# A change to a kernel

A Trainium2 kernel in Tile for eight cores. Each change is traced through the code before it is run; then its result is given, and at the end why.

## The inputs

From the reference program:

~~~python
kernel_name = 'mk_perceiver_d1_seqx_r2_4ba89f'
~~~

The reference program's inputs, by name, type and shape, before any split over the cores:

~~~text
x: bfloat16 [2, 512, 512]
ctx_1024: bfloat16 [2, 8192, 512]
L0_attn_Wq: bfloat16 [512, 512]
L0_attn_Wkv: bfloat16 [512, 128]
L0_attn_Wo: bfloat16 [512, 512]
L0_attn_norm_w: bfloat16 [512]
L0_attn_norm_b: bfloat16 [512]
L0_attn_out_norm_w: bfloat16 [512]
L0_attn_out_norm_b: bfloat16 [512]
L0_ffn_router_w: bfloat16 [8, 512]
L0_ffn_w_gate: bfloat16 [8, 1024, 512]
L0_ffn_w_up: bfloat16 [8, 1024, 512]
L0_ffn_w_down: bfloat16 [8, 512, 1024]
~~~

## The kernel

This version passes the check below.

~~~python
from contextlib import ExitStack
import concourse.bass as bass
from concourse import mybir
F32 = mybir.dt.float32
F16 = mybir.dt.float16
BF16 = mybir.dt.bfloat16
U32 = mybir.dt.uint32
ACT = mybir.ActivationFunctionType
ALU = mybir.AluOpType
AX = mybir.AxisListType
GROUPS = [list(range(8))]
EPS = 1e-5
NF = 8
WAIT = {"PE": 0, "DVE": 0, "ACT": 0, "POOL": 0, "SP": 0.0}
class View:
    def __init__(self, tile, region=None, n=0, chain=()):
        self.tile, self.region, self.n, self.chain = tile, region, n, chain
    def __getitem__(self, idx):
        if self.region is not None:
            return View(self.tile, self.region, self.n, self.chain + (("__getitem__", (idx,), {}),))
        idx = idx if isinstance(idx, tuple) else (idx,)
        region, n = [], 1
        for d, size in enumerate(self.tile.shape):
            i = idx[d] if d < len(idx) else slice(None)
            r = range(size)[i] if isinstance(i, slice) else range(i, i + 1)
            region.append((r[0], r[-1] + 1))
            if d:
                n *= len(r)
        return View(self.tile, region, n, (("__getitem__", (idx,), {}),))
    def __getattr__(self, name):
        if name.startswith("__"):
            raise AttributeError(name)
        def call(*a, **k):
            n = self.n
            if name == "broadcast_to":
                n = 1
                for v in a[0][1:]:
                    n *= v
            return View(self.tile, self.region, n, self.chain + ((name, a, k),))
        return call
    def real(self):
        v = self.tile.get()
        for name, a, k in self.chain:
            v = getattr(v, name)(*a, **k)
        return v
class LazyTile:
    def __init__(self, pool, shape, dtype, name, bufs, tag):
        self.pool, self.shape, self.dtype, self.name, self.bufs, self.tag = pool, list(shape), dtype, name, bufs, tag
        self.handle, self.log, self.ops = None, [], []
    def get(self):
        if self.handle is None:
            kw = {} if self.bufs is None else {"bufs": self.bufs}
            self.handle = self.pool.pool.tile(self.shape, self.dtype, name=self.name, **kw)
        return self.handle
class LazyPool:
    def __init__(self, prog, pool, bufs, psum=False):
        self.prog, self.pool, self.bufs, self.psum, self.tags = prog, pool, bufs, psum, {}
    def tile(self, shape, dtype, name, bufs=None):
        t = LazyTile(self, shape, dtype, name, bufs, self.tags.setdefault(name, []))
        t.line = t.tag
        if self.psum and name in ("r", "m"):
            t.line = self.tags.setdefault((name, self.prog.lane), [])
            t.line.append(t)
        t.limit = bufs or self.bufs
        t.tag.append(t)
        return View(t)
class Op:
    def __init__(self, eng, fn, dur, group, after=0.0):
        self.eng, self.fn, self.dur, self.group, self.after = eng, fn, dur, group, after
        self.preds, self.tiles, self.alts = {}, [], [(eng, fn, dur, None)]
def is16(v):
    return v.tile.dtype in (BF16, F16) and not v.tile.pool.psum
class Prog:
    def __init__(self):
        self.ops, self.group, self.lane = [], 0, 0
    def add(self, eng, fn, dur, reads, writes, after=0.0):
        op = Op(eng, fn, dur, self.group, after)
        i = len(self.ops)
        for v, w in [(v, False) for v in reads] + [(v, True) for v in writes]:
            t = v.tile
            region = None if t.pool.psum else v.region
            for region2, w2, j in t.log:
                if (w or w2) and j != i and (region is None or all(a < d and c < b for (a, b), (c, d) in zip(region, region2))):
                    op.preds[j] = max(op.preds.get(j, 0.0), 1.0 if w and not w2 and self.ops[j].after else 0.0)
            t.log.append((region, w, i))
            if not t.ops or t.ops[-1] != i:
                t.ops.append(i)
            if t not in op.tiles:
                op.tiles.append(t)
        self.ops.append(op)
        return op
    def order(self):
        ops = self.ops
        succ = [[] for _ in ops]
        for i, op in enumerate(ops):
            for j in op.preds:
                succ[j].append(i)
        path = [0.0] * len(ops)
        for i in range(len(ops) - 1, -1, -1):
            path[i] = ops[i].dur + ops[i].after + max([path[k] + 0.15 for k in succ[i]], default=0.0)
        key = [(op.group, -path[i], i) for i, op in enumerate(ops)]
        left = [len(op.preds) for op in ops]
        ready_at = [0.0] * len(ops)
        pend = {e: set() for e in ("PE", "DVE", "ACT", "POOL", "SP")}
        for i, op in enumerate(ops):
            if not left[i]:
                for alt in op.alts:
                    pend[alt[0]].add(i)
        free = dict.fromkeys(pend, 9.0)
        free["SP"] = 9.8
        done, start, table = 0, [None] * len(ops), None
        opened, live, seen, fin = {}, {}, {}, {}
        sp_next = [i for i, op in enumerate(ops) if op.eng == "SP"][::-1]
        while done < len(ops):
            best = None
            for e, cand in pend.items():
                picks = []
                for i in cand:
                    op = ops[i]
                    if e == "SP" and i != sp_next[-1]:
                        continue
                    t0 = max(ready_at[i], free[e])
                    ok = True
                    for t in op.tiles:
                        if t.handle is None and id(t) not in opened:
                            tag = id(t.tag)
                            if t.line[seen.get(id(t.line), 0)] is not t or len(live.setdefault(tag, set())) >= t.limit:
                                ok = False
                                break
                            t0 = max(t0, fin.get(tag, 0.0))
                    if not ok:
                        continue
                    if e == "ACT" and op.alts[0][3] not in (None, table):
                        t0 += 1.28
                    if len(op.alts) > 1:
                        ends = {n: max(t0 if n == e else ready_at[i], free[n]) + d for n, _, d, _ in op.alts}
                        if min(ends, key=ends.get) != e:
                            continue
                    picks.append((t0, key[i], i, e))
                if not picks:
                    continue
                pick = min(picks)
                end = pick[0] + next(alt[2] for alt in ops[pick[2]].alts if alt[0] == e)
                soon = [p for p in picks if p[1] < pick[1] and p[0] - pick[0] < WAIT[e] * (end - p[0])]
                if soon:
                    pick = min(soon, key=lambda p: p[1])
                if best is None or pick[0] < best[0]:
                    best = pick
            t0, _, i, e = best
            op = ops[i]
            op.eng, op.fn, op.dur, op_table = next(alt for alt in op.alts if alt[0] == e)
            for t in op.tiles:
                if id(t) not in opened:
                    tag = id(t.tag)
                    opened[id(t)] = True
                    seen[id(t.line)] = seen.get(id(t.line), 0) + 1
                    live.setdefault(tag, set()).add(id(t))
            dur = op.dur
            table = op_table or table
            start[i] = t0
            free[op.eng] = t0 + dur
            end = t0 + dur
            for alt in op.alts:
                pend[alt[0]].discard(i)
            if op.eng == "SP":
                sp_next.pop()
            for k in succ[i]:
                o = ops[k]
                lat = op.after or (0.0 if op.eng == o.eng == "PE" else 0.13 if op.eng == o.eng else 0.18)
                if o.preds[i]:
                    lat = o.preds[i]
                ready_at[k] = max(ready_at[k], end + lat)
                left[k] -= 1
                if not left[k]:
                    for alt in o.alts:
                        pend[alt[0]].add(k)
            for t in op.tiles:
                t.count = getattr(t, "count", len(t.ops)) - 1
                if t.count == 0:
                    tag = id(t.tag)
                    live[tag].discard(id(t))
                    fin[tag] = max(fin.get(tag, 0.0), end + 0.18)
            done += 1
        self.start = start
        return sorted(range(len(ops)), key=lambda i: (start[i], i))
    def issue(self):
        for i in self.order():
            self.ops[i].fn()
def views(x):
    return [v for v in x if isinstance(v, View)]
def real(x):
    return x.real() if isinstance(x, View) else x
class Engine:
    def __init__(self, prog, name, eng):
        self.prog, self.name, self.eng = prog, name, eng
    def plan(self, m, *a, **k):
        outs = views([a[0]] if a else []) + views([k[x] for x in ("out", "accum_out") if x in k])
        ins_ = views(a[1:]) + views([v for n, v in k.items() if n not in ("out", "accum_out")])
        n, table = outs[0].n, None
        if self.name == "PE":
            dur = max(0.035, max(n, 1) * 0.00051)
        elif self.name == "DVE":
            if m in ("tensor_reduce", "bn_stats", "max", "max_index"):
                n = max(v.n for v in ins_)
            fast = all(is16(v) for v in outs + [v for v in ins_ if v.n > 1])
            if m in ("tensor_copy", "tensor_scalar"):
                rate = 0.25 if fast else 0.5 if all(v.tile.dtype in (BF16, F16) for v in outs + ins_) else 1.0
            elif m == "tensor_tensor":
                rate = 0.5 if fast else 1.0
            else:
                rate = 1.0
            dur = 0.07 + n * 0.00104 * rate + (0.06 if m == "scalar_tensor_tensor" else 0.0)
            if m == "tensor_scalar" and ins_[0].tile.pool.psum:
                dur += 0.07
        elif self.name == "ACT":
            dur = 0.045 + n * 0.0009 + (0.09 if "accum_out" in k else 0.0)
            if m == "activation":
                f = k["func"]
                if not isinstance(k.get("scale", 1.0), float) and n < 128:
                    dur = 0.29
                table = "gelu" if f == ACT.Gelu_apprx_tanh else "exp" if f in (ACT.Exp, ACT.Tanh) else None
        elif k.get("op") == ALU.pow:
            dur = 0.35 + 0.16 * n
        else:
            dur = 0.03 + n * (0.0009 if m == "memset" else 0.0021)
        eng = self.eng
        def fn():
            getattr(eng, m)(*[real(x) for x in a], **{n_: real(v) for n_, v in k.items()})
        return (self.name, fn, dur, table), ins_, outs
    def __getattr__(self, m):
        if m.startswith("__"):
            raise AttributeError(m)
        return lambda *a, **k: either(self.prog, self.plan(m, *a, **k))
def either(prog, *plans):
    op = prog.add(*plans[0][0][:1], None, 0.0, *plans[0][1:])
    op.alts = [p[0] for p in plans]
    op.dur = min(p[0][2] for p in plans)
    return op
def input_shard_spec():
    al = ("core_a", "core_b", "hbm")
    return {
        "ctx_1024": (None, al, None),
        "L0_ffn_w_gate": (None, al, None),
        "L0_ffn_w_up": (None, al, None),
        "L0_ffn_w_down": (None, None, al),
    }
def kernel(tc, ins, outs):
    nc = tc.nc
    x, ctx = ins["x"], ins["ctx_1024"]
    out = outs[0]
    prog = Prog()
    pe, dve, act, pool = (Engine(prog, n, e) for n, e in
                          (("PE", nc.tensor), ("DVE", nc.vector), ("ACT", nc.scalar), ("POOL", nc.gpsimd)))
    with (
        tc.sbuf_pool(name="cst", bufs=1) as cst_,
        tc.sbuf_pool(name="wk", bufs=2) as wk_,
        tc.sbuf_pool(name="sm", bufs=2) as sm_,
        tc.psum_pool(name="ps", bufs=1) as ps_,
    ):
        cst, wk, sm = LazyPool(prog, cst_, 1), LazyPool(prog, wk_, 2), LazyPool(prog, sm_, 2)
        ps = LazyPool(prog, ps_, 1, psum=True)
        def copy(out, in_):
            either(prog, act.plan("copy", out=out, in_=in_), dve.plan("tensor_copy", out=out, in_=in_))
        def sbuf_tt(**k):
            either(prog, dve.plan("tensor_tensor", **k), pool.plan("tensor_tensor", **k))
        def load(out, in_, us, transpose=False, late=1.3):
            f = nc.sync.dma_start_transpose if transpose else nc.sync.dma_start
            return prog.add("SP", lambda: f(out=real(out), in_=real(in_)), us, [], [out], after=late)
        crossed = []
        def send(dst, src, sem, us, **how):
            def fn():
                c = cc[0]
                inc = c.remote_dma_broadcast_einops(dst.real(), src.real(), remote_sem=S[sem], **how)
                c.wait_inc(S[sem], inc, acquire=[dst.real()])
            op = prog.add("POOL", fn, 0.06, [src], [dst], after=us + (2.0 if sem < 4 else 1.1))
            op.preds[opened[0]] = 0.0
            return op
        def send_all(parts, sem, us):
            def fn():
                c = cc[0]
                inc = sum(c.remote_dma_broadcast_einops(d.real(), v.real(), remote_sem=S[sem], **how) for d, v, how in parts)
                c.wait_inc(S[sem], inc, acquire=[d.real() for d, _, _ in parts])
            op = prog.add("POOL", fn, 0.1, [v for _, v, _ in parts], [d for d, _, _ in parts], after=us + 1.1)
            op.preds[opened[0]] = 0.0
        def G():
            return ps.tile([128, 512], F32, name="g", bufs=3)
        def PO():
            return ps.tile([128, 512], F32, name="po", bufs=2)
        def RT(shape=(128, 512), dt=F32):
            return ps.tile(list(shape), dt, name="r", bufs=2)
        def MT(shape=(128, 512), dt=F32):
            return ps.tile(list(shape), dt, name="m", bufs=1)
        xn = [cst.tile([128, 4, 512], BF16, name=f"xn{b}") for b in range(2)]
        cn = [[cst.tile([128, 4, 512], BF16, name=f"cn{b}{c}") for c in range(2)] for b in range(2)]
        ctxT = [[cst.tile([128, 4, 512], BF16, name=f"ctxT{c}" if b == 0 else f"ctxT1{c}") for c in range(2)] for b in range(2)]
        for k in range(4):
            load(xn[0][:, k, :], x[0, k * 128:(k + 1) * 128, :], 0.39)
        xs = cst.tile([128, 512], BF16, name="xs")
        transposes = []
        pid = []
        def load_own(b):
            def fn():
                if not pid:
                    pid.append(nc.sync.partition_id())
                nc.sync.dma_start(out=xs[0:64].real(), in_=x[b, bass.ds(pid[0] * 64, 64), :])
            prog.add("SP", fn, 0.4, [], [xs[0:64]], after=1.5)
        def load_ctxT(b, c):
            transposes.append(load(ctxT[b][c][:], ctx[b, c * 512:(c + 1) * 512, :], 1.87, True))
        def load_cn(b, c):
            load(cn[b][c][:], ctx[b, c * 512:(c + 1) * 512, :].rearrange("(k p) d -> p k d", p=128), 1.57)
        for c in range(2):
            load_ctxT(0, c)
            load_cn(0, c)
        load(xn[1][:], x[1].rearrange("(k p) d -> p k d", p=128), 1.57)
        xT = [cst.tile([128, 4, 512], BF16, name="xT", bufs=2) for b in range(2)]
        transposes.append(load(xT[1][:], x[1], 1.87, True))
        load_ctxT(1, 0)
        load_ctxT(1, 1)
        wgT = cst.tile([128, 4, 1024], BF16, name="wgT")
        wuT = cst.tile([128, 4, 1024], BF16, name="wuT")
        for t, n, c in ((wgT, "gate", 0), (wgT, "gate", 1), (wuT, "up", 0)):
            w_ = ins["L0_ffn_w_" + n][c * 4:(c + 1) * 4].rearrange("e f d -> (e f) d")
            transposes.append(load(t[:, :, c * 512:(c + 1) * 512], w_, 1.87, True))
        warm = cst.tile([128, 512], BF16, name="warm")
        dve.memset(warm[:], 0.0)
        idb = cst.tile([128, 128], BF16, name="idb")
        idf = cst.tile([128, 128], F32, name="idf")
        for t in (idb, idf):
            pool.memset(t[:], 1.0)
            pool.affine_select(out=t[:], in_=t[:], compare_op=ALU.is_equal, fill=0.0, base=0,
                               pattern=[[-1, 128]], channel_multiplier=1)
        mhalf = cst.tile([128, 4], F32, name="mhalf")
        pool.memset(mhalf[:], -0.5)
        idh = cst.tile([128, 128], F16, name="idh")
        pool.tensor_copy(out=idh[:], in_=idf[:])
        onesh = cst.tile([128, 128], F16, name="onesh")
        pool.memset(onesh[:], 1.0)
        nw = cst.tile([128, 4], F32, name="nw")
        nb = cst.tile([128, 4], F32, name="nb")
        rwT = cst.tile([128, 4, 8], BF16, name="rwT")
        csr = cst.tile([128, 8], F32, name="csr")
        def warmup(n):
            t = G()
            for i in range(n):
                pe.matmul(t[:], warm[:, 0:128], warm[:], start=True, stop=True)
        def stats(src, eps1, mul, n):
            st = sm.tile([64, 6], F32, name="st" + n)
            dve.bn_stats(out=st[:], in_=src)
            mv = sm.tile([64, 2], F32, name="mv" + n)
            dve.bn_aggr(out=mv[:], in_=st[:])
            r = sm.tile([64, 1], F32, name="r" + n)
            dve.tensor_scalar(out=r[:], in0=mv[:, 1:2], scalar1=mul, scalar2=eps1, op0=ALU.mult, op1=ALU.add)
            pool.tensor_tensor(out=r[:], in0=r[:], in1=mhalf[0:64, 0:1], op=ALU.pow)
            return mv, r
        recv = [cst.tile([128, 4, 2, 512], BF16, name=f"recv{b}") for b in range(2)]
        kva = [cst.tile([68, 4, 8, 16], F16, name=f"kva{b}") for b in range(2)]
        vv = [cst.tile([128, 4, 64], F16, name=f"vv{b}") for b in range(2)]
        hsa = [cst.tile([128, 2, 8, 2, 64], BF16, name=f"hsa{b}") for b in range(2)]
        wba = [[recv[b][:, 2 * i:2 * i + 2].rearrange("p a h f -> p (a h f)").bitcast(F16)
                .rearrange("p (r e t) -> p r e t", r=8, e=4) for i in range(2)] for b in range(2)]
        CUT = [(0, 2), (2, 3), (3, 4)]
        yr = [[cst.tile([128, j1 - j0, 8, 64], BF16, name=f"yr{b}{i}") for i, (j0, j1) in enumerate(CUT)] for b in range(2)]
        def fsrc(b, i):
            p, a0, a1 = ((0, 0, 2), (64, 0, 1), (64, 1, 2))[i]
            return recv[b][p:p + 64, a0:a1].rearrange("p a h f -> p (a h f)").rearrange("p (r f) -> p r f", r=8)
        fa = [[fsrc(b, i) for i in range(3)] for b in range(2)]
        nmd = cst.tile([128, 4, 128], F16, name="nmd")
        pool.memset(nmd[:], 0.0)
        ones_col = cst.tile([128, 1], F16, name="ones_col")
        pool.memset(ones_col[:], 1.0)
        for b in range(2):
            pool.memset(kva[b][64:68], 1.0)
        shared = [t[:] for t in recv + vv + hsa + yr[0] + yr[1]] + [t[0:64] for t in kva]
        rbm = [cst.tile([128, 2, 512], F32, name=f"rbm{b}") for b in range(2)]
        def prep_x(b, k):
            tp = ps.tile([128, 4, 128], BF16, name="r" if k % 2 or b else "po", bufs=2)
            for j in range(4):
                pe.transpose(tp[:, j, :], xn[b][:, k, j * 128:(j + 1) * 128], idb[:])
            copy(out=xT[b][:, :, k * 128:(k + 1) * 128], in_=tp[:])
        class Rows:
            def __init__(self, b):
                self.b = b
                self.mv = cst.tile([128, 4, 2], F32, name=f"mv4{b}")
                self.rf = cst.tile([128, 2, 4], F32, name=f"rf{b}")
                self.hl = cst.tile([128, 2, 2, 4], F16, name=f"hl{b}")
            def stats(self, k):
                st = sm.tile([128, 6], F32, name=f"sta{k}", bufs=1)
                dve.bn_stats(out=st[:], in_=xn[self.b][:, k, :])
                dve.bn_aggr(out=self.mv[:, k, :], in_=st[:])
            def rstd(self, a, b):
                r = self.rf[:, 0, a:b]
                dve.tensor_scalar(out=r, in0=self.mv[:, a:b, 1], scalar1=EPS, scalar2=None, op0=ALU.add)
                pool.tensor_tensor(out=r, in0=r, in1=mhalf[:, a:b], op=ALU.pow)
            def split(self):
                dve.tensor_tensor(out=self.rf[:, 1, :], in0=self.mv[:, :, 0], in1=self.rf[:, 0, :], op=ALU.mult)
                dve.tensor_copy(out=self.hl[:, 0], in_=self.rf[:])
                dve.tensor_tensor(out=self.hl[:, 1], in0=self.rf[:], in1=self.hl[:, 0], op=ALU.subtract)
            def bc(self, s):
                pb = ps.tile([128, 512], F32, name="r", bufs=2)
                for k in range(4):
                    for i in range(2):
                        pe.matmul(pb[:, k * 128:(k + 1) * 128], self.hl[:, i, s, k:k + 1].broadcast_to((128, 128)), idh[:],
                                  start=(i == 0), stop=(i == 1))
                copy(out=rbm[self.b][:, s, :], in_=pb[:])
        cs = [cst.tile([128, NF], F32, name=f"cs{b}") for b in range(2)]
        def colsum(b, f):
            act.activation(out=warm[:], in_=cn[b][f // 4][:, f % 4, :], func=ACT.Copy, scale=-1.0, accum_out=cs[b][:, f:f + 1])
        def prep1():
            r1 = Rows(1)
            for k in range(4):
                r1.stats(k)
            r1.rstd(0, 4)
            yield 6
            r1.split()
            yield 1
            r1.bc(0)
            r1.bc(1)
            yield 1
            tp = RT((128, 2, 4), BF16)
            for i, nme in enumerate(("norm_w", "norm_b")):
                pe.transpose(tp[:, i, :], rows[nme][:], idb[:4, :4])
            dve.tensor_copy(out=nw[:], in_=tp[:, 0, :])
            dve.tensor_copy(out=nb[:], in_=tp[:, 1, :])
            yield 1
            tp = RT((128, 4, 8), BF16)
            for k in range(4):
                pe.transpose(tp[:, k, :], rw[:, k * 128:(k + 1) * 128], idb[:8, :8])
            dve.tensor_copy(out=rwT[:], in_=tp[:])
            yield 2
            pc = RT((128, 8))
            for k in range(4):
                pe.matmul(pc[:], onesh[:], rwT[:, k, :], start=(k == 0), stop=(k == 3))
            dve.tensor_copy(out=csr[:], in_=pc[:])
            yield 0
        def weight_transposes():
            n_ = 0
            for n in ("up", "down"):
                for e in range(4 if n == "up" else 0, 8):
                    tp = ps.tile([128, 4, 128], BF16, name="g", bufs=3)
                    src = wnat[n, e // 4]
                    for j in range(4):
                        pe.transpose(tp[:, j, :], src[:, e % 4, j * 128:(j + 1) * 128], idb[:])
                    if n == "down":
                        o = wdT[e // 4][:, e % 4, :].rearrange("p (f j) -> p j f", j=4)
                    else:
                        o = wuT[:, :, e * 128:(e + 1) * 128]
                    copy(out=o, in_=tp[:])
                    n_ += 1
                    if n_ % 2 == 0:
                        yield
        pgs, gelus = {}, []
        POOL_F = ()
        GROUP1 = {0: 0, 1: 3}
        def gemms(b, s0):
            hT = cst.tile([128, NF, 512], F16, name="hT", bufs=2)
            po = {}
            xs = {}
            def gemm2(k, f):
                if f == 0:
                    po[k] = PO() if b == 1 or k < 2 else MT() if k == 2 else RT()
                pe.matmul(po[k][:], hT[:, f].rearrange("p (m k) -> p k m", k=4)[:, k], cn[b][f // 4][:, f % 4, :],
                          start=(f == 0), stop=(f == NF - 1))
            def send_part(k):
                pt = wk.tile([128, 2, 512], BF16, name=f"pt{k}", bufs=1)
                copy(out=pt[:, 0], in_=po[k][:])
                dve.tensor_tensor(out=pt[:, 1], in0=po[k][:], in1=pt[:, 0], op=ALU.subtract)
                send(recv[b][:, k], pt[:], s0 + k, 0.73, rearrange="R (S p) h f -> S (R p) h f")
            def scale(f, pg):
                u = wk.tile([128, 512], F32, name="u", bufs=4)
                dve.tensor_tensor(out=u[:], in0=pg[:], in1=rbm[b][:, 0, :], op=ALU.mult)
                xs[f] = u
            def act_mul(f):
                xx = wk.tile([128, 512], F16, name="xx", bufs=4)
                g = wk.tile([128, 512], F16, name="g", bufs=4)
                kw = dict(out=xx[:], in0=rbm[b][:, 1, :], scalar=cs[b][:, f:f + 1], in1=xs.pop(f)[:], op0=ALU.mult, op1=ALU.add)
                if b == 1 and f in POOL_F:
                    mc = wk.tile([128, 512], F32, name="th", bufs=2)
                    act.activation(out=mc[:], in_=rbm[b][:, 1, :], func=ACT.Identity, scale=cs[b][:, f:f + 1])
                    pool.tensor_tensor(out=xx[:], in0=kw["in1"], in1=mc[:], op=ALU.add)
                else:
                    dve.scalar_tensor_tensor(**kw)
                act.activation(out=g[:], in_=xx[:], func=ACT.Gelu_apprx_tanh)
                gelus.append(len(prog.ops) - 1)
                sbuf_tt(out=hT[:, f, :], in0=g[:], in1=xx[:], op=ALU.mult)
            def gemm1(b, f):
                pg = G()
                for k in range(4):
                    pe.matmul(pg[:], ctxT[b][f // 4][:, k, (f % 4) * 128:(f % 4 + 1) * 128], xT[b][:, k, :],
                              start=(k == 0), stop=(k == 3))
                    if k == 1:
                        yield
                pgs[b, f] = pg
            LAG = 4
            NK = 4 if b == 0 else 2
            for f in range(NF):
                prog.group = GROUP1[b]
                if (b, f) not in pgs:
                    yield from gemm1(b, f)
                pg = pgs[b, f]
                colsum(b, f)
                scale(f, pg)
                act_mul(f)
                yield
                prog.group = (0, 3)[b]
                if f >= LAG:
                    for k in range(NK):
                        gemm2(k, f - LAG)
                        if k % 2:
                            yield
            prog.group = (0, 3)[b]
            if b == 0:
                rest = [(k, f) for f in (4, 5) for k in range(4)] + [(k, f) for k in range(4) for f in (6, 7)]
            else:
                rest = [(k, f) for f in range(NF - LAG, NF) for k in range(2)] + [(k, f) for k in range(2, 4) for f in range(NF)]
            for i, (k, f) in enumerate(rest):
                gemm2(k, f)
                if f == NF - 1:
                    send_part(k)
                if i % 2 == 1:
                    yield
        def wide(t, k):
            return t[:, k:k + 2].rearrange("p a t -> p (a t)")
        x2 = [cst.tile([64, 512], F32, name=f"x2{b}") for b in range(2)]
        z0 = cst.tile([128, 512], F16, name="z0")
        hs = cst.tile([128, 512], BF16, name="hs")
        dw = cst.tile([128, 8, 64], F16, name="dw")
        qTas = [cst.tile([68, 8, 64], F16, name=f"qTa{b}") for b in range(2)]
        zT = cst.tile([128, 5, 64], F16, name="zT")
        on = cst.tile([128, 5, 64], F16, name="on")
        oT = cst.tile([128, 5, 64], F16, name="oT")
        x2T = cst.tile([128, 9, 64], BF16, name="x2T")
        x2hl = cst.tile([128, 2, 512], BF16, name="x2hl")
        for t in (zT, on, oT, x2T):
            pool.memset(t[:, t.tile.shape[1] - 1, :], 0.0)
        for t in (z0, hs, dw, xs, x2hl, *qTas):
            pool.memset(t[64:t.tile.shape[0]], 0.0)
        def attention(b, s0):
            x1p = MT() if b == 0 else PO()
            for k in range(4):
                for h in range(2):
                    pe.matmul(x1p[:], sel[:, k:k + 2].rearrange("p k i a -> p (k i a)"), recv[b][:, k, h, :],
                              start=(k == 0 and h == 0), stop=False)
                if k >= 1 and k < 3:
                    yield 2
            pe.matmul(x1p[:], idb[:], xs[:], start=False, stop=True)
            mv, r = stats(x1p[0:64], EPS * EPS, 1.0 + EPS, f"b{b}")
            dve.tensor_scalar(out=z0[0:64], in0=x1p[0:64], scalar1=mv[:, 0:1], scalar2=r[:], op0=ALU.subtract, op1=ALU.mult)
            x1 = wk.tile([64, 512], F32, name="x1", bufs=1)
            copy(out=x1[:], in_=x1p[0:64])
            yield 5
            tz = RT((128, 4, 64))
            for k in range(4):
                pe.matmul(tz[:, k, :], z0[:, k * 128:(k + 1) * 128], idh[:, 0:64], start=True, stop=True)
            for k in range(4):
                either(prog, dve.plan("tensor_scalar", out=zT[:, k, :], in0=tz[:, k, :], scalar1=nw[:, k:k + 1],
                                      scalar2=nb[:, k:k + 1], op0=ALU.mult, op1=ALU.add),
                       act.plan("activation", out=zT[:, k, :], in_=tz[:, k, :], func=ACT.Identity, scale=nw[:, k:k + 1],
                                bias=nb[:, k:k + 1]))
            yield 3
            pk = MT((128, 2, 64))
            for k in range(4):
                pe.matmul(pk[:, 0, :], wkv[:, k, :], zT[:, k, :], start=(k == 0), stop=(k == 3))
            for k in range(4):
                pe.matmul(pk[:, 1, :], wide(zT, k), wkv[:, k, 64:128], start=(k == 0), stop=(k == 3))
            kk = wk.tile([64, 64], F16, name="kk", bufs=1)
            copy(out=kk[:], in_=pk[0:64, 0, :])
            vk = wk.tile([64, 64], F16, name="vk", bufs=1)
            copy(out=vk[:], in_=pk[0:64, 1, :])
            send_all([(kva[b][0:64], kk[:].rearrange("p (j t) -> p j t", j=4), dict(repeat="R p j t -> S p j R t")),
                      (vv[b][:], vk[:].rearrange_multi_partition("(j p) f -> j p f", j=4), dict(repeat="R j p f -> S (R p) j f"))],
                     s0, 0.36)
            qTa = qTas[b]
            pq = RT((128, 4, 64))
            for c in range(4):
                for k in range(4):
                    pe.matmul(pq[:, c, :], wq[:, k, c * 128:(c + 1) * 128], zT[:, k, :], start=(k == 0), stop=(k == 3))
            dve.tensor_scalar(out=qTa[0:64, 0::2, :], in0=pq[0:64], scalar1=0.125, scalar2=None, op0=ALU.mult)
            act.activation(out=qTa[0:64, 1::2, :], in_=pq[64:128], func=ACT.Copy, scale=0.125)
            xb = wk.tile([64, 512], F32, name="xb", bufs=1)
            sbuf_tt(out=xb[:], in0=x1[:], in1=onb[:], op=ALU.add)
            yield 5
            for hp in range(4):
                if hp == 2:
                    yield 2
                s = RT()
                pe.matmul(s[:], qTa[:, 2 * hp:2 * hp + 2, :].rearrange("p a t -> p (a t)"),
                          kva[b][:].rearrange("p j r t -> p (j r t)"), start=True, stop=True)
                dve.tensor_reduce(out=nmd[:, hp, 64 + hp:65 + hp], in_=s[:], axis=AX.X, op=ALU.max, negate=True)
            yield 3
            nmT = MT((128, 4, 128))
            for hp in range(4):
                pe.matmul(nmT[:, hp, :], nmd[:, hp, :], idh[:], start=True, stop=True)
            copy(out=qTa[64:68].rearrange("p (c a) t -> p c (a t)", c=4), in_=nmT[64:68])
            yield 2
            pav = MT((128, 4, 65))
            pj = []
            def scores(j):
                st = RT()
                pe.matmul(st[:], kva[b][:, j].rearrange("p r t -> p (r t)"),
                          qTa[:].rearrange("p h t -> p (h t)"), start=True, stop=True)
                p = wk.tile([128, 512], F16, name="p", bufs=4)
                act.activation(out=p[:], in_=st[:], func=ACT.Exp)
                pj.append(p)
            def av(j):
                for hp in range(4):
                    pe.matmul(pav[:, hp, 0:64], pj[j][:, hp * 128:(hp + 1) * 128], vv[b][:, j, :],
                              start=(j == 0 and hp == 0), stop=False, skip_group_check=True)
                    pe.matmul(pav[:, hp, 64:65], pj[j][:, hp * 128:(hp + 1) * 128], ones_col[:],
                              start=False, stop=(j == 3 and hp == 3), skip_group_check=True)
            scores(0)
            scores(1)
            yield 2
            scores(2)
            scores(3)
            av(0)
            yield 2
            av(1)
            av(2)
            yield 1
            av(3)
            rl = sm.tile([128, 4], F32, name="rl")
            dve.reciprocal(out=rl[:], in_=pav[:, :, 64])
            dve.tensor_tensor(out=on[:, 0:4], in0=pav[:, :, 0:64], in1=rl[:].unsqueeze(2).broadcast_to((128, 4, 64)), op=ALU.mult)
            yield 2
            to = RT((128, 4, 128))
            for hp in range(4):
                pe.matmul(to[:, hp, :], wide(on, hp), idh[:], start=True, stop=True)
            copy(out=oT[0:64, 0:4], in_=to[0:64, :, 0:64])
            copy(out=oT[64:128, 0:4], in_=to[0:64, :, 64:128])
            yield 2
            po = RT()
            for c in range(4):
                pe.matmul(po[:], wide(oT, c), wo[:, c, :], start=(c == 0), stop=(c == 3))
            mv, r = stats(po[0:64], EPS, 1.0, f"c{b}")
            t = wk.tile([64, 512], F32, name="t", bufs=1)
            dve.scalar_tensor_tensor(out=t[:], in0=po[0:64], scalar=mv[:, 0:1], in1=onw[:], op0=ALU.subtract, op1=ALU.mult)
            dve.scalar_tensor_tensor(out=x2[b][0:64], in0=t[:], scalar=r[:], in1=xb[:], op0=ALU.mult, op1=ALU.add)
            yield 4
        def router(b, s0, s1):
            copy(out=x2hl[0:64, 0], in_=x2[b][:])
            sbuf_tt(out=x2hl[0:64, 1], in0=x2[b][:], in1=x2hl[0:64, 0], op=ALU.subtract)
            th = MT((128, 8, 64))
            for h in range(2):
                for k in range(4):
                    pe.matmul(th[:, h * 4 + k, :], x2hl[:, h, k * 128:(k + 1) * 128], idb[:, 0:64], start=True, stop=True)
            mv, r = stats(x2[b][0:64], EPS, 1.0, f"d{b}")
            dve.tensor_scalar(out=hs[0:64], in0=x2[b][0:64], scalar1=mv[:, 0:1], scalar2=r[:], op0=ALU.subtract, op1=ALU.mult)
            copy(out=x2T[:, 0:8], in_=th[:])
            yield 3
            tb = RT((128, 4, 64))
            for k in range(4):
                pe.matmul(tb[:, k, :], hs[:, k * 128:(k + 1) * 128], idb[:, 0:64], start=True, stop=True)
            for i in range(2):
                hsb = wk.tile([128, 2, 64], BF16, name=f"hsb{i}", bufs=1)
                copy(out=hsb[:], in_=tb[:, 2 * i:2 * i + 2])
                send(hsa[b][:, i], hsb[:], s0 if i == 0 else s1, 0.73, repeat="R p k t -> S p R k t")
            pl = MT((128, 8))
            for k in range(8):
                pe.matmul(pl[:], wide(x2T, k), rwT[:, k % 4, :], start=(k == 0), stop=(k == 7))
            lg = sm.tile([64, 8], F32, name="lg")
            dve.scalar_tensor_tensor(out=lg[:], in0=csr[0:64], scalar=mv[:, 0:1], in1=pl[0:64], op0=ALU.mult, op1=ALU.subtract)
            dve.tensor_scalar(out=lg[:], in0=lg[:], scalar1=r[:], scalar2=-1.0, op0=ALU.mult, op1=ALU.mult)
            top = sm.tile([64, 8], F32, name="top")
            dve.max(out=top[:], in_=lg[:])
            ix = sm.tile([64, 8], U32, name="ix")
            dve.max_index(out=ix[:], in_max=top[:], in_values=lg[:])
            ixf = sm.tile([64, 2], F32, name="ixf")
            dve.tensor_copy(out=ixf[:], in_=ix[:, 0:2])
            S28 = (64, 2, 8)
            lg2 = lg[:].unsqueeze(1).broadcast_to(S28)
            tm2 = top[:, 0:2].unsqueeze(2).broadcast_to(S28)
            oh = sm.tile([64, 2, 8], F32, name="oh")
            dve.tensor_tensor(out=oh[:], in0=iota8[0:64].unsqueeze(1).broadcast_to(S28),
                              in1=ixf[:].unsqueeze(2).broadcast_to(S28), op=ALU.is_equal)
            d = sm.tile([64, 2, 8], F32, name="d")
            dve.tensor_tensor(out=d[:], in0=lg2, in1=tm2, op=ALU.subtract)
            e = sm.tile([64, 2, 8], F32, name="e")
            dve.tensor_scalar(out=e[:], in0=d[:], scalar1=0.0, scalar2=None, op0=ALU.min)
            act.activation(out=e[:], in_=e[:], func=ACT.Exp)
            fa_ = sm.tile([64, 2, 8], F32, name="fa_")
            dve.scalar_tensor_tensor(out=fa_[:], in0=lg2, scalar=-1.0, in1=tm2, op0=ALU.mult, op1=ALU.max)
            kp = sm.tile([64, 2, 8], F32, name="kp")
            dve.scalar_tensor_tensor(out=kp[:], in0=fa_[:], scalar=-0.02, in1=d[:], op0=ALU.mult, op1=ALU.is_le)
            dve.scalar_tensor_tensor(out=kp[:, 1], in0=oh[:, 0], scalar=1.0, in1=kp[:, 1], op0=ALU.is_lt, op1=ALU.mult)
            dve.tensor_tensor(out=e[:], in0=e[:], in1=kp[:], op=ALU.mult)
            sg = sm.tile([64, 2], F32, name="sg")
            dve.tensor_reduce(out=sg[:], in_=e[:], axis=AX.X, op=ALU.add)
            dve.tensor_scalar(out=sg[:], in0=sg[:], scalar1=2.0, scalar2=None, op0=ALU.mult)
            dve.reciprocal(out=sg[:], in_=sg[:])
            W = sm.tile([64, 8], F32, name="W")
            dve.tensor_scalar(out=W[:], in0=oh[:, 0], scalar1=sg[:, 0:1], scalar2=None, op0=ALU.mult)
            dve.scalar_tensor_tensor(out=W[:], in0=oh[:, 1], scalar=sg[:, 1:2], in1=W[:], op0=ALU.mult, op1=ALU.add)
            dve.tensor_tensor(out=dw[0:64], in0=idh[0:64, 0:64].unsqueeze(1).broadcast_to((64, 8, 64)),
                              in1=W[:].unsqueeze(2).broadcast_to((64, 8, 64)), op=ALU.mult)
            yield 5
            pw = RT()
            pe.matmul(pw[:], onesh[:], dw[:].rearrange("p e t -> p (e t)"), start=True, stop=True)
            for i in range(2):
                wb = wk.tile([128, 4, 64], F16, name=f"wb{i}", bufs=1)
                copy(out=wb[:].rearrange("p e t -> p (e t)"), in_=pw[:, i * 256:(i + 1) * 256])
                send(wba[b][i], wb[:], s0 + 1 + i, 1.46, repeat="R p e t -> S p R e t")
            yield 0
        def moe(b, s0):
            ha = cst.tile([128, 8, 512], BF16, name="hT", bufs=2)
            for e in range(8):
                pg, pu = G(), PO()
                for w_, p_ in ((wgT, pg), (wuT, pu)):
                    for k in range(4):
                        pe.matmul(p_[:].rearrange("p (r t) -> p r t", r=8), w_[:, k, e * 128:(e + 1) * 128],
                                  hsa[b][:, k // 2, :, k % 2, :], start=(k == 0), stop=(k == 3))
                        if k % 2:
                            yield
                th = wk.tile([128, 512], F32, name="th", bufs=2)
                act.activation(out=th[:], in_=pg[:], func=ACT.Tanh, scale=0.5)
                a = wk.tile([128, 512], F32, name="u", bufs=4)
                dve.scalar_tensor_tensor(out=a[:], in0=th[:], scalar=1.0, in1=pg[:], op0=ALU.add, op1=ALU.mult)
                m = wk.tile([128, 512], F32, name="m", bufs=2)
                dve.tensor_tensor(out=m[:], in0=a[:], in1=pu[:], op=ALU.mult)
                sbuf_tt(out=ha[:, e, :].rearrange("p (r t) -> p r t", r=8), in0=m[:].rearrange("p (r t) -> p r t", r=8),
                                   in1=wba[b][e // 4][:, :, e % 4, :], op=ALU.mult)
            for i, (j0, j1) in enumerate(CUT):
                prog.group += 0.1
                n = j1 - j0
                ys = wk.tile([128, 8, n, 64], BF16, name=f"ys{i}", bufs=1)
                py = [PO() if jj == 0 else G() for jj in range(n)]
                order = [(jj, e) for jj in range(n) for e in range(8)]
                for n_, (jj, e) in enumerate(order):
                    j = j0 + jj
                    pe.matmul(py[jj][:], wdT[e // 4][:, e % 4, j * 128:(j + 1) * 128], ha[:, e, :], start=(e == 0), stop=(e == 7))
                    if e == 7:
                        v = py[jj][:].rearrange("p (r t) -> p r t", r=8)
                        if n == 1:
                            act.copy(out=ys[:, 0:4, jj, :], in_=v[:, 0:4])
                            dve.tensor_copy(out=ys[:, 4:8, jj, :], in_=v[:, 4:8])
                        else:
                            copy(out=ys[:, :, jj, :], in_=v)
                send(yr[b][i][:], ys[:], s0 + i, 0.37 * n, rearrange="R p S j t -> S p j R t")
        ov = out.rearrange("b (r t) d -> b t r d", r=8)
        def home(b, s0):
            for i, (j0, j1) in enumerate(CUT):
                n = j1 - j0
                pz = RT((128, n * 128))
                for jj in range(n):
                    for R in range(0, 8, 2):
                        pe.matmul(pz[:, jj * 128:(jj + 1) * 128], yr[b][i][:, jj, R:R + 2, :].rearrange("p r t -> p (r t)"), idb[:], start=(R == 0), stop=(R == 6),
                                  skip_group_check=True)
                c_ = slice(j0 * 128, j1 * 128)
                prog.group += 0.01
                fo = wk.tile([64, n * 128], BF16, name=f"fo{i}", bufs=1)
                dve.tensor_tensor(out=x2[b][:, c_], in0=pz[0:64], in1=x2[b][:, c_], op=ALU.add)
                dve.tensor_tensor(out=fo[:], in0=pz[64:128], in1=x2[b][:, c_], op=ALU.add)
                send(fa[b][i], fo[:], s0 + i, 0.37 * n, repeat="R p f -> S p R f")
                prog.add("SP", lambda s_=fa[b][i], d_=ov[b][:, :, c_]: nc.sync.dma_start(out=d_, in_=s_.real()), 0.4, [fa[b][i]], [])
        cc, S = [None], []
        def open_collective():
            cc[0] = es.enter_context(tc.collective(replica_groups=GROUPS, shared_outs=[v.real() for v in shared], sems=30))
            S.extend(cc[0].sems)
        load_cn(1, 0)
        load_cn(1, 1)
        load_own(0)
        rows = {}
        for i, n in enumerate(["norm_w", "norm_b"]):
            t = cst.tile([4, 128], BF16, name=n + "r")
            load(t[:], ins["L0_attn_" + n].rearrange("(k p) -> k p", p=128), 0.2)
            rows[n] = t
        rw = cst.tile([8, 512], BF16, name="rw")
        load(rw[:], ins["L0_ffn_router_w"][:, :], 0.2)
        wkv = cst.tile([128, 4, 128], BF16, name="wkv")
        load(wkv[:], ins["L0_attn_Wkv"].rearrange("(k p) d -> p k d", p=128), 0.73)
        wq = cst.tile([128, 4, 512], BF16, name="wq")
        load(wq[:], ins["L0_attn_Wq"].rearrange("(k p) d -> p k d", p=128), 1.57)
        onw = cst.tile([64, 512], BF16, name="onw")
        load(onw[:], ins["L0_attn_out_norm_w"].rearrange("(o d) -> o d", o=1).broadcast_to((64, 512)), 0.2)
        onb = cst.tile([64, 512], BF16, name="onb")
        load(onb[:], ins["L0_attn_out_norm_b"].rearrange("(o d) -> o d", o=1).broadcast_to((64, 512)), 0.2)
        wo = cst.tile([128, 4, 512], BF16, name="wo")
        load(wo[:], ins["L0_attn_Wo"].rearrange("(k p) d -> p k d", p=128), 1.57)
        sel = cst.tile([128, 5, 16, 4], BF16, name="sel")
        pool.memset(sel[:], 0.0)
        selm = cst.tile([128, 16], F32, name="selm")
        iota8 = cst.tile([128, 8], F32, name="iota8")
        pool.iota(iota8[:], pattern=[[1, 8]], base=0, channel_multiplier=0, allow_small_or_imprecise_dtypes=True)
        def run(gen):
            for _ in gen:
                pass
        prog.group = 0
        warmup(5)
        dummy = cst.tile([128, 1], F32, name="dummy")
        act.activation(out=dummy[:], in_=idf[:, 0:1], func=ACT.Gelu_apprx_tanh)
        dve.tensor_reduce(out=selm[:], in_=idf[:].rearrange("p (r i) -> p i r", r=8), axis=AX.X, op=ALU.add)
        for k in range(4):
            pool.tensor_copy(out=sel[:, k, :, k], in_=selm[:])
        r0 = Rows(0)
        for k in range(4):
            prep_x(0, k)
            r0.stats(k)
            if k == 2:
                r0.rstd(0, 3)
        r0.rstd(3, 4)
        r0.split()
        r0.bc(0)
        r0.bc(1)
        opened = [len(prog.ops)]
        op = prog.add("POOL", open_collective, 0.3, [], [], after=4.5)
        for i, o in enumerate(prog.ops):
            if o in transposes:
                op.preds[i] = 0.0
        run(gemms(0, 0))
        prog.group = 1
        run(prep1())
        prog.group = 2
        run(attention(0, 4))
        load_own(1)
        wnat = {}
        for n, tags in (("up", ("", "cn01")), ("down", ("xn0", "rbm0"))):
            for c in range(1 if n == "up" else 0, 2):
                t = cst.tile([128, 4, 512], BF16, name=tags[c])
                for e in range(4):
                    w_ = ins["L0_ffn_w_" + n][c * 4 + e]
                    if n == "down":
                        load(t[:, e, :].rearrange("p (j f) -> p j f", j=4), w_.rearrange("(p j) f -> p j f", p=128), 0.39)
                    else:
                        load(t[:, e, :], w_, 0.39)
                wnat[n, c] = t
        prog.group = 3
        run(gemms(1, 5))
        prog.group = 2
        op = act.activation(out=dummy[:], in_=idf[:, 0:1], func=ACT.Exp)
        for i in gelus:
            op.preds[i] = 0.0
        run(router(0, 9, 28))
        prog.group = 5
        wdT = [cst.tile([128, 4, 512], BF16, name="xT", bufs=2) for i in range(2)]
        run(weight_transposes())
        prog.group = 4
        prog.lane = 1
        run(attention(1, 12))
        run(router(1, 25, 29))
        prog.group = 6
        prog.lane = 0
        run(moe(0, 13))
        prog.group = 7
        home(0, 16)
        prog.group = 8
        run(moe(1, 19))
        prog.group = 10
        home(1, 22)
        with tc.manual_schedule(), ExitStack() as es:
            prog.issue()
~~~

## The check

Each version is built for the chip and then run in the instruction-level simulator with its race detector on. The run must end, and the outputs must be finite and agree with the reference within bounds. A version can fail by a data race, a semaphore race, a deadlock, NaN or inf, wrong values, a read of memory that it has not written, or a refusal by the build. The simulator fills memory that was never written with NaN and refuses most reads of bytes that still belong to an earlier tile. Tile gives a tile its slot at its first write; tiles of one tag take their slots in the order in which the code first writes them, while other ready work may be reordered; a deadlock over slots is found when the kernel is built.

## Change 1, to the kernel above

~~~diff
--- before.py
+++ after.py
@@ -334,7 +334,6 @@
         idh = cst.tile([128, 128], F16, name="idh")
         pool.tensor_copy(out=idh[:], in_=idf[:])
         onesh = cst.tile([128, 128], F16, name="onesh")
-        pool.memset(onesh[:], 1.0)
         nw = cst.tile([128, 4], F32, name="nw")
         nb = cst.tile([128, 4], F32, name="nb")
         rwT = cst.tile([128, 4, 8], BF16, name="rwT")
@@ -365,11 +364,7 @@
             return recv[b][p:p + 64, a0:a1].rearrange("p a h f -> p (a h f)").rearrange("p (r f) -> p r f", r=8)
         fa = [[fsrc(b, i) for i in range(3)] for b in range(2)]
         nmd = cst.tile([128, 4, 128], F16, name="nmd")
-        pool.memset(nmd[:], 0.0)
         ones_col = cst.tile([128, 1], F16, name="ones_col")
-        pool.memset(ones_col[:], 1.0)
-        for b in range(2):
-            pool.memset(kva[b][64:68], 1.0)
         shared = [t[:] for t in recv + vv + hsa + yr[0] + yr[1]] + [t[0:64] for t in kva]
         rbm = [cst.tile([128, 2, 512], F32, name=f"rbm{b}") for b in range(2)]
         def prep_x(b, k):
@@ -483,7 +478,7 @@
                 gelus.append(len(prog.ops) - 1)
                 sbuf_tt(out=hT[:, f, :], in0=g[:], in1=xx[:], op=ALU.mult)
             def gemm1(b, f):
-                pg = G()
+                pg = {3: MT, 4: RT}.get(f, G)() if b == 0 else G()
                 for k in range(4):
                     pe.matmul(pg[:], ctxT[b][f // 4][:, k, (f % 4) * 128:(f % 4 + 1) * 128], xT[b][:, k, :],
                               start=(k == 0), stop=(k == 3))
@@ -530,10 +525,19 @@
         oT = cst.tile([128, 5, 64], F16, name="oT")
         x2T = cst.tile([128, 9, 64], BF16, name="x2T")
         x2hl = cst.tile([128, 2, 512], BF16, name="x2hl")
-        for t in (zT, on, oT, x2T):
-            pool.memset(t[:, t.tile.shape[1] - 1, :], 0.0)
-        for t in (z0, hs, dw, xs, x2hl, *qTas):
-            pool.memset(t[64:t.tile.shape[0]], 0.0)
+        def clear(after):
+            n = len(prog.ops)
+            pool.memset(nmd[:], 0.0)
+            pool.memset(ones_col[:], 1.0)
+            pool.memset(onesh[:], 1.0)
+            for b in range(2):
+                pool.memset(kva[b][64:68], 1.0)
+            for t in (xs, z0, zT, *qTas, on, oT, x2hl, x2T, hs, dw):
+                part = t[:, t.tile.shape[1] - 1, :] if t.tile in (zT.tile, on.tile, oT.tile, x2T.tile) else t[64:t.tile.shape[0]]
+                pool.memset(part, 0.0)
+            pool.iota(iota8[:], pattern=[[1, 8]], base=0, channel_multiplier=0, allow_small_or_imprecise_dtypes=True)
+            for op in prog.ops[n:]:
+                op.preds[after] = 0.0
         def attention(b, s0):
             x1p = MT() if b == 0 else PO()
             for k in range(4):
@@ -757,7 +761,6 @@
             S.extend(cc[0].sems)
         load_cn(1, 0)
         load_cn(1, 1)
-        load_own(0)
         rows = {}
         for i, n in enumerate(["norm_w", "norm_b"]):
             t = cst.tile([4, 128], BF16, name=n + "r")
@@ -779,7 +782,6 @@
         pool.memset(sel[:], 0.0)
         selm = cst.tile([128, 16], F32, name="selm")
         iota8 = cst.tile([128, 8], F32, name="iota8")
-        pool.iota(iota8[:], pattern=[[1, 8]], base=0, channel_multiplier=0, allow_small_or_imprecise_dtypes=True)
         def run(gen):
             for _ in gen:
                 pass
@@ -794,12 +796,13 @@
         for k in range(4):
             prep_x(0, k)
             r0.stats(k)
-            if k == 2:
-                r0.rstd(0, 3)
-        r0.rstd(3, 4)
+        r0.rstd(0, 4)
+        pow0 = len(prog.ops) - 1
         r0.split()
         r0.bc(0)
         r0.bc(1)
+        clear(pow0)
+        load_own(0)
         opened = [len(prog.ops)]
         op = prog.add("POOL", open_collective, 0.3, [], [], after=4.5)
         for i, o in enumerate(prog.ops):
~~~

### Trace

1. The diff, hunk by hunk.
   - The early `pool.memset(onesh[:], 1.0)` goes.
   - The early memsets of `nmd`, `ones_col` and `kva[b][64:68]` go.
   - `gemm1` for b = 0 takes tag "m" at f = 3 and tag "r" at f = 4 instead of "g".
   - The padding memsets move into a new `clear(after)`, which also holds the moved memsets and the `iota8` iota, and adds a predecessor to each.
   - `load_own(0)` leaves its place after `load_cn(1, 1)`.
   - The early iota goes.
   - `r0.rstd` becomes one call over 0..4, `pow0` records an index, and `clear(pow0)` and `load_own(0)` come before `opened`.

2. Is every removed initialisation still made, on the same bytes? The removed list is `onesh`, `nmd`, `ones_col`, `kva[0/1][64:68]`, the last middle index of `zT, on, oT, x2T`, rows from 64 of `z0, hs, dw, xs, x2hl, qTa0, qTa1`, and `iota8`. In `clear` the tuple is `(xs, z0, zT, *qTas, on, oT, x2hl, x2T, hs, dw)`: 4 last-index members, plus 5 of 128 rows and 2 `qTas`, making 11, equal to 4 + 7 before. The test `t.tile in (zT.tile, ...)` compares LazyTile objects, which define no equality, so it is identity. For `zT` of shape [128,5,64] the part is `t[:, 4, :]`; for `x2T`, `t[:, 8, :]`; for `qTas`, `t[64:68]`; for `xs`, `t[64:128]`. The bytes and values match.

3. Does any reader precede its writer in program order? `Prog.add` makes edges only to entries already in `t.log`, so a reader added before `clear` would get no edge. Operations added before `clear(pow0)` are loads, `warmup`, the `dummy` activation, the `selm` reduce, the `sel` copies, `prep_x`, and `r0`. `prep_x` reads `xn` and `idb`. `bc` reads `hl` and `idh`. The pow reads `mhalf`, whose memset stays put. None reads a moved tile. The first readers are `pc` in `prep1` (`onesh`), then `attention` and `router`, all added after `clear`. Their logs then hold the memset: `kva[b][:]` covers rows 0..68 and overlaps 64..68; `pe.matmul(x1p[:], idb[:], xs[:], ...)` overlaps both the memset of 64..128 and the DMA of 0..64. The reads are ordered after their writes.

4. Closure names: `clear` reads `iota8`, assigned well after the definition but before the call; `nmd`, `ones_col`, `onesh`, `kva` and `xs` are kernel locals assigned earlier. The `xs = {}` inside `gemms` is local to that generator. `n`, `b`, `t`, `op` and `part` are local to `clear`. Names resolve.

5. `pow0 = len(prog.ops) - 1` follows `r0.rstd(0, 4)`, whose last operation is the pool `tensor_tensor` with pow. Its ancestors are the DVE tensor_scalar, the four `bn_aggr` and the loads of `xn0`, plus the `mhalf` memset. None is in `clear`, so `op.preds[after] = 0.0` makes no cycle. The range `prog.ops[n:]` holds exactly the Pool operations just added.

6. `rstd(0, 4)` reads `mv[:, 0:4, 1]`, writes `rf[:, 0, 0:4]`, with `mhalf[:, 0:4]` of width 4. The old pair covered 0..3 and 3..4. The same elements are produced, and `r0.split` overlaps them by region.

7. `load_own(0)` is now after the loads up to `wo` in SP order. Can SP stall on it? `order` takes SP strictly by `sp_next`. Its only write is `xs[0:64]`, disjoint from the memset of `xs[64:128]`, so it has no predecessor. `pid` is filled by this call before `load_own(1)` reuses it; the latter gets a write-after-read edge from the x1p matmul of batch 0. Moving the load behind independent loads costs time only. The index `opened = [len(prog.ops)]` is still taken immediately before the collective operation, so sends keep the right predecessor.

8. Can a memset of `kva[b][64:68]` meet a peer's write? Peers write rows 0..64, the declared shared part; the rows are disjoint whichever comes first. The attention matmul depends on both. The moved memsets become ready at the pow, whereas the open waits for all `transposes`, so they are also expected earlier on Pool.

9. PSUM tags. For b = 0 the sequence by f is g, g, g, m, r, g, g, g. Banks remain 3 + 2 + 2 + 1 = 8 since no tag or depth is added. All are one-bank [128,512] F32 tiles, legal for TensorE writes and the DVE read in `scale`.

10. Does the single "m" slot lock up? Line order in lane 0: pg(0,3), then `po[2]` created at f = 4 by `gemm2(2, 0)`, then `x1p`. pg(0,3) ends with `scale(3, pg)`, needing `rbm[0]` and its four matmuls; neither uses `po[2]`. `po[2]` needs hT[0], coming from pg(0,0) in "g". So pg(0,3) opens, is read, is released, and `po[2]` opens; `x1p` opens after `po[2]` is released, and its k = 2 matmuls need `send_part(2)` by data anyway.

11. Does "r" lock up? Lane 0: prep_x tiles k = 1, 3; two `bc` tiles; pg(0,4); `po[3]`; then the `prep1` tiles. At pg(0,4) the limit 2 may be filled by both `bc` tiles; each ends with its copy into `rbm`, needing only `hl` and `idh`. Then pg(0,4) and `po[3]` may be live together. By data pg(0,4) needs only ctxT, xT and `rbm`, and the `u` tile of its `scale` waits for `act_mul(0)`, so it frees its slot without `po[3]`. With `po[3]` held, one slot remains for `prep1`, the same as before. Lane 1 tiles need `recv[1]`, which follows batch 0's stage, and cannot take the slots first.

12. Does "g" with six tiles instead of eight stay consistent? Its line is creation order: warmup, 0, 1, 2, 5, 6, 7 and later ones. Tiles 5..7 need only their own matmuls and scale to retire. No wait points backwards, and the last trip f = 7 matches f = 0.

13. Accumulation: pg(0,3) and pg(0,4) start with `start=(k == 0)` in a bank of their own while live. The Trainium skill's PSUM page says the first matmul clears the bits of its bank and quadrants; no other open group shares that bank under one tile per slot.

14. Weighing: the riskiest new access is pg(0,3) in the one-slot "m" tag ahead of `po[2]`; it closes because `scale(f, pg)` retires it without any `gemm2`. The moved memsets close by the `t.log` edges of step 3. A shift of the greedy schedule is the remaining uncertainty. The forecast is a pass.

Verdict before the run: it passes the check (chance of passing: 90 in 100).

### Result

The version passed the check.

## Why change 1 passed

A near version read memory that it had not written, or went out of bounds:

~~~text
concourse.bass_interp.WorkerFailure: Worker process crashed during simulation: 1 (exit code 1), 2 (exit code 1), 3 (exit code 1), 4 (exit code 1), 5 (exit code 1), 6 (exit code 1), 8 (exit code 1)
Worker 1 raised RuntimeError: Attempt to read data for sbuf tensor xs_195 (id: 25) accessed memory that's partially uninitialized
(The other workers' errors are in this exception's `raised`, and on stderr.)
~~~

From that version to this one:

~~~diff
--- before.py
+++ after.py
@@ -803,4 +803,5 @@
         r0.bc(1)
         clear(pow0)
+        load_own(0)
         opened = [len(prog.ops)]
         op = prog.add("POOL", open_collective, 0.3, [], [], after=4.5)
~~~

The place most easily broken is `xs`. The change deletes `load_own(0)` from its spot after `load_cn(1, 1)`, and that load is the only writer of `xs[0:64]` for batch 0. The added `clear` fills `xs[64:128]` alone, through `t[64:t.tile.shape[0]]`. The batch 0 reader, `pe.matmul(x1p[:], idb[:], xs[:], start=False, stop=True)`, takes all 128 rows.

The line that keeps it right is the re-added `load_own(0)` after `clear(pow0)`. It stands before `run(attention(0, 4))`, so its write is in `t.log` when the matmul is added, and `Prog.add` gives the matmul an edge to it.

The near version differs by that line only. Its message names `xs_195` as "partially uninitialized": rows 64 to 127 cleared, rows 0 to 63 not written. The message does not name the instruction, but the code leaves only this batch 0 matmul: `attention` alone reads this tile, and its batch 1 read follows `load_own(1)`. The later `load_own(1)` cannot serve, since it is added after `attention(0, 4)` and is ordered behind that read. The rule comes from the check: a version can fail by a read of memory that it has not written.

The other moved initialisers are also added before `prep1`, `attention` and `router`. The extra "m" and "r" tiles retire through `scale`, which needs no `gemm2`.

On a chip. No chip run of this version is shown, and a pass in the simulator leaves that open.

The trace in hindsight. The forecast was right. Steps 3 and 7 decide it: step 3 names the DMA of rows 0..64 and the memset of 64..128 as writers ahead of the `xs` read, and step 7 follows the moved load. Step 14 ranks pg(0,3) in "m" as riskiest, while the near version broke at `xs`. Step 8's pool order and step 14's schedule doubt were estimates; the pass settles the second for the simulated build, and does not show the first, on which step 8's argument does not rest. Step 2's count of 11 parts (4 plus 5 plus 2) and step 9's 8 banks recount correctly. Step 12's six "g" tiles are the `gemm1` tiles of batch 0 other than pg(0,3) and pg(0,4), also correct. Two lists are incomplete, with no effect on the conclusions: step 3 leaves out the initialisers that stay (`warm`, `idb`, `idf`, `mhalf`, `idh`, `sel`), none of which reads a moved tile, and step 5 leaves the `bn_stats` operations out of the ancestors. No step's conclusion is false.

To carry over. When loads and memsets that fill different rows of one tile are moved, check that each row range still has its writer added before the first full-tile read, in a program whose edges come only from operations already logged.
